# A change to a kernel

A Trainium2 kernel in raw Bass. Each change is traced through the code before it is run; then its result is given, and at the end why.

## The inputs

From the reference program:

~~~python
kernel_name = 'mk_prb_d1_jaxref_r4_a5697a'
_drawn_inputs = setup_inputs
def setup_inputs(seed: int=0):
    np.random.seed(seed)
    _w = jnp.asarray
    def _L0_attn_setup():
        import jax, jax.numpy as jnp
        import numpy as np
        DIM = 256
        B, N = (8, 1024)
        EPS = 1e-06
        key = jax.random.key(seed)
        k1, k2, k3, k4 = jax.random.split(key, 4)
        x = jax.random.normal(k1, (B, N, DIM), dtype=jnp.float32)
        s = 1.0 / np.sqrt(DIM)
        W_qkv = jax.random.uniform(k2, (3 * DIM, DIM), jnp.float32, -s, s)
        W_out = jax.random.uniform(k3, (DIM, DIM), jnp.float32, -s, s)
        b_out = jax.random.uniform(k4, (DIM,), jnp.float32, -s, s)
        return {'x': x, 'W_qkv': W_qkv, 'W_out': W_out, 'b_out': b_out}
    _L0_attn_in = _L0_attn_setup()
    def _L0_ffn_setup():
        import jax, jax.numpy as jnp
        import numpy as np
        B, T, C = (2, 128, 256)
        I = 1024
        E = 8
        K = 2
        key = jax.random.key(seed)
        ks = jax.random.split(key, 8)
        s = 0.02
        return {'x': jax.random.normal(ks[0], (B, T, C), jnp.float32), 'Wr1': jax.random.normal(ks[1], (C, C // 4), jnp.float32) * s, 'br1': jnp.zeros((C // 4,), jnp.float32), 'Wr2': jax.random.normal(ks[2], (C // 4, E), jnp.float32) * s, 'br2': jnp.zeros((E,), jnp.float32), 'Ws1': jax.random.normal(ks[3], (C, I), jnp.float32) * s, 'bs1': jnp.zeros((I,), jnp.float32), 'Ws2': jax.random.normal(ks[4], (I, C), jnp.float32) * s, 'bs2': jnp.zeros((C,), jnp.float32), 'We1': jax.random.normal(ks[5], (E, C, I), jnp.float32) * s, 'be1': jnp.zeros((E, I), jnp.float32), 'We2': jax.random.normal(ks[6], (E, I, C), jnp.float32) * s, 'be2': jnp.zeros((E, C), jnp.float32)}
    _L0_ffn_in = _L0_ffn_setup()
    _d = {'L0_attn_x': _L0_attn_in['x'], 'L0_attn_W_qkv': _L0_attn_in['W_qkv'], 'L0_attn_W_out': _L0_attn_in['W_out'], 'L0_attn_b_out': _L0_attn_in['b_out'], 'L0_ffn_Wr1': _L0_ffn_in['Wr1'], 'L0_ffn_br1': _L0_ffn_in['br1'], 'L0_ffn_Wr2': _L0_ffn_in['Wr2'], 'L0_ffn_br2': _L0_ffn_in['br2'], 'L0_ffn_Ws1': _L0_ffn_in['Ws1'], 'L0_ffn_bs1': _L0_ffn_in['bs1'], 'L0_ffn_Ws2': _L0_ffn_in['Ws2'], 'L0_ffn_bs2': _L0_ffn_in['bs2'], 'L0_ffn_We1': _L0_ffn_in['We1'], 'L0_ffn_be1': _L0_ffn_in['be1'], 'L0_ffn_We2': _L0_ffn_in['We2'], 'L0_ffn_be2': _L0_ffn_in['be2']}
    _x0 = _d['L0_attn_x']
    _d['L0_attn_x'] = jax.random.normal(jax.random.fold_in(jax.random.key(seed), 1), (8, 512, 256), dtype=_x0.dtype)
    del _x0
    return _d
def setup_inputs(seed=0):
    import zlib
    import numpy as np
    out = dict(_drawn_inputs(seed))
    spreads = {'L0_ffn_br1': (0.0, 0.1),
     'L0_ffn_br2': (0.0, 0.1),
     'L0_ffn_bs1': (0.0, 0.1),
     'L0_ffn_bs2': (0.0, 0.1),
     'L0_ffn_be1': (0.0, 0.35),
     'L0_ffn_be2': (0.0, 0.1)}
    factors = {'L0_attn_W_qkv': 3.697, 'L0_attn_W_out': 3.624}
    for name, (base, spread) in spreads.items():
        noise = np.random.default_rng([zlib.crc32(name.encode()), seed]).standard_normal(out[name].shape)
        drawn = base * np.exp(spread * noise) if base else spread * noise
        out[name] = jnp.asarray(drawn.astype(out[name].dtype))
    for name, factor in factors.items():
        out[name] = (out[name] * factor).astype(out[name].dtype)
    return out
~~~

## The kernel

This version passes the check below. Parts that the changes do not touch are left out, as marked.

~~~python
import concourse.bass as bass
from concourse import mybir
from contextlib import ExitStack
P = 128
ROWS, C, I, E = 4096, 256, 1024, 8
NB, SEQ = 8, 512
TB = SEQ // P
NG = ROWS // P
HID = C // 4
TILE = 256
NT = (2 * ROWS + E * (TILE - 1)) // TILE
NS = ROWS // TILE
N1 = NS // 2
N2 = N1 + NT
NALL = NT + NS
COLS = NT * 2
# ... lines 17 to 23 stand in the diff
LN_EPS, EPS = 1e-5, 1e-6
THREE = ((0, 0), (0, 1), (1, 0))
def build_program(nc, x, wts, wa, wr, br1, wr2, br2, b1, b2, bo, out):
    f32, f16, i32 = mybir.dt.float32, mybir.dt.float16, mybir.dt.int32
    ALU, ACT, AX = mybir.AluOpType, mybir.ActivationFunctionType, mybir.AxisListType
    ds = bass.ds
    SC = S_Q / (S_X * S_W)
    rows_d = nc.dram_tensor("rows_scratch", (ROWS, 2 * C), f16).ap()
    xT_d = nc.dram_tensor("rows_T_scratch", (NB, P, 4 * SEQ), f16).ap()
    base_d = nc.dram_tensor("base_scratch", (ROWS, C), f32).ap()
    ys_d = nc.dram_tensor("expert_out_scratch", (NT * TILE, C), f32).ap()
    x_v = x.rearrange("(b p t) c -> b p (t c)", b=NB, t=TB)
    base_v = base_d.rearrange("(b p t) c -> b p (t c)", b=NB, t=TB)
    rows_v = rows_d.rearrange("(b p t) c -> b p (t c)", b=NB, t=TB)
    xT_s = xT_d.rearrange("b p (s u n) -> u b p s n", s=4, u=2)
    base_s = base_d.rearrange("(b p u h) c -> u b p (h c)", b=NB, u=2, h=2)
    out_s = out.rearrange("(b p u h) c -> u b p (h c)", b=NB, u=2, h=2)
    ys_v = ys_d.rearrange("(j p h) c -> j p (h c)", p=P, h=2)
    ctx = ExitStack()
    with ctx:
        def sem(name):
            return ctx.enter_context(nc.semaphore(name))
        def sem2(name):
            return [sem(name + "_even"), sem(name + "_odd")]
        def sb(stack, name, shape, dt):
            return stack.enter_context(nc.sbuf_tensor(name, shape, dt))
        Wt = sb(ctx, "expert_weights", [P, NCH, 2, CHUNK], f16)
        stage = sb(ctx, "weight_stage", [P, 2, CHUNK], f32)
        xg = sb(ctx, "tile_rows", [P, 2, 2, 2 * C], f16)
        xt = sb(ctx, "tile_rows_T", [P, 2, 4, TILE], f16)
        list_i = sb(ctx, "list_rows", [P, COLS], i32)
        pos_i = sb(ctx, "places", [P, NG * 2], i32)
# ... lines 56 to 95 left out
        base_c = stage[:, :, 2 * C:4 * C]
        bob = yg[:, 0, 0, :]
        scratch = Wt[:, SCR:NCH, :, :].rearrange("p a s n -> p (a s n)")
# ... lines 99 to 133 left out
        before, ones = carve([P], f16), carve([P], f16)
        ranks = carve([NG + 1, E], f32)
        assert at[0] <= (NCH - SCR) * 2 * CHUNK
# ... lines 137 to 151 left out
        w_in, wo_in, w_hi, w_lo = sem2("weight_loaded"), sem2("opening_weight_loaded"), sem("weight_hi_done"), sem("weight_lo_done")
# ... lines 153 to 174 left out
        def chunk_of(c, part):
            return Wt[:, ds(c, 1), part, :].rearrange("p a n -> p (a n)")
        @block.sync
        def _(sp):
            def batch(v, b):
                return v[ds(b, 1)].rearrange("a p n -> (a p) n")
            def shared(v, g, u):
                return v[u, ds(g, 1)].rearrange("a p n -> (a p) n")
# ... lines 183 to 194 left out
                sp.dma_start(xs[:, q, :], batch(x_v, b)).then_inc(x_in[q], 16)
            def base_out(b, q):
                sp.wait_ge(n_d, b * 4 + 8)
                sp.dma_start(batch(base_v, b), xo[:, q, :]).then_inc(base_st[q], 16)
            def xo_load(b, q, g):
                sp.wait_ge(base_st[q], g * 16 + 16)
                sp.dma_start(xo[:, q, :], batch(x_v, b)).then_inc(xo_in[q], 16)
            def xT_out(b, q):
                sp.wait_ge(xth_d, b + 1)
                sp.wait_ge(xtl_d, b + 1)
                sp.dma_start(batch(xT_d, b), xT[:, q, :, :, :].rearrange("p s c n -> p (s c n)")).then_inc(xT_st[q], 16)
            for b in range(2):
                rows_out(b, b)
                x_load(b + 2, b)
            for b in range(2):
                xT_out(b, b)
            with sp.Fori(0, NB // 2 - 2) as g:
                for q in range(2):
                    b = g * 2 + q
                    rows_out(b + 2, q)
                    x_load(b + 4, q)
                    base_out(b, q)
                    xo_load(b + 2, q, g)
                    xT_out(b + 2, q)
            for b in (NB - 4, NB - 3):
                rows_out(b + 2, b % 2)
                base_out(b, b % 2)
                xo_load(b + 2, b % 2, b // 2)
                xT_out(b + 2, b % 2)
            sp.wait_ge(xT_st[0], 2 * 16)
            for u in range(2):
# ... lines 226 to 239 stand in the diff
                sp.wait_ge(y_ev, J + 1)
# ... lines 241 to 248 stand in the diff
                sp.wait_ge(xT_st[u], (NB // 2 + 1) * 16)
            rows_in(2, 1, 0)
# ... lines 251 to 261 stand in the diff
                sp.dma_start(ys_v[ds(j, 1)].rearrange("a p n -> (a p) n"), ysb[:, q, :]).then_inc(y_st[q], 16)
            def closing_rows(g, u):
                sp.wait_ge(up_ps, g * 8 + 4 * (N2 + u - 1))
                sp.dma_start(xt[:, 1 - u, :, :], xT_s[u, ds(g + N1 // 2, 1)].rearrange("a p s n -> (a p) s n")).then_inc(xs_in[1 - u], 16)
            with sp.Fori(0, NT // 2 - 1) as g:
                for q in range(2):
                    y_out(g, q)
            y_out(NT // 2 - 1, 0)
            closing_rows(0, 0)
            y_out(NT // 2 - 1, 1)
            closing_rows(0, 1)
            y_out(NT // 2, 0)
            def base_load(g, u):
                sp.dma_start(base_c[:, 1 - u, :], shared(base_s, g + N1 // 2, u)).then_inc(bs_in[1 - u], 16)
            def late_load(g, u):
                sp.dma_start(stage[:, u, 0:2 * C], shared(base_s, g, u)).then_inc(lt_in[u], 16)
            sp.wait_ge(w_lo, 2 + NCH)
            for u in range(2):
                sp.wait_ge(y_st[u], (N1 // 2 + 1) * 16)
            for u in range(2):
                base_load(0, u)
                late_load(0, u)
            def closing_out(g, u):
                sp.wait_ge(y_ev, g * 2 + (N2 + 3 + u))
                sp.dma_start(shared(out_s, g + N1 // 2, u), ysb[:, 1 - u, :]).then_inc(y_st[1 - u], 16)
            def late_out(g, u):
                sp.wait_ge(lt_d, g * 2 + (u + 3))
                sp.dma_start(shared(out_s, g, u), stage[:, u, 0:2 * C]).then_inc(lt_st[u], 16)
            def closing(g, u, rows_ahead=True):
                closing_out(g, u)
                if rows_ahead:
# ... lines 293 to 298 left out
            with sp.Fori(0, N1 // 2 - 2) as g:
# ... lines 300 to 302 left out
            closing(N1 // 2 - 2, 1, rows_ahead=False)
# ... lines 304 to 312 left out
        def _(pool):
            for q in range(2):
                pool.dma_start(stage[:, q, :], wa[q]).then_inc(w_in[q], 16)
# ... lines 316 to 343 left out
            count(tok, [[SEQ, NB], [1, TB], [0, 2]], base=-(ROWS // 2), by_partition=TB).then_inc(consts_up, 1)
            with pool.Fori(0, CH_OPEN // 2) as g:
                for q in range(2):
                    pool.wait_ge(w_lo, g * 2 + q + 1)
                    pool.dma_start(stage[:, q, :],
                                   wts[ds(g * 2 + q, 1)].rearrange("a p n -> (a p) n")).then_inc(w_in[q], 16)
            pool.wait_ge(n_d, NB * 4 + 4)
# ... lines 351 to 354 left out
            def gather(g, q):
                j = g * 2 + q
                pool.wait_ge(tr3_d, j + 1)
                pool.tensor_copy(idxc[:, q, :], list_i[:, ds(j * 2, 2)]).then_inc(idx_d, 1)
                for r in range(2):
                    pool.wait_ge(rows_st[r], (NB // 2 + 1) * 16)
# ... lines 361 to 365 left out
            with pool.Fori(0, NT // 2) as g:
# ... lines 367 to 369 left out
            def expert_rows(g, u, late):
                i = g * 2 + u
                pool.wait_ge(lt_d if late else cb_d, i + 1)
                pool.tensor_copy(idxy[:, u, late, :], pos_i[:, ds(i * 4 + (0 if late else 4 * N1), 4)]).then_inc(idy_d[late], 1)
# ... lines 374 to 380 left out
            with pool.Fori(0, N1 // 2) as g:
# ... lines 382 to 385 left out
        def _(act):
            A = nc.scalar.activation
            def split_hi(q, turn, dst, loaded=w_in):
                act.wait_ge(loaded[q], turn * 16 + 16)
                A(dst, stage[:, q, :], ACT.Copy, scale=S_W).then_inc(w_hi, 1)
# ... lines 391 to 396 left out
                A(xhl[:, q, :, 0, :], xn[:, :, :], ACT.Copy).then_inc(xhi_d, 1)
            def xT_hi(b, q, turn):
                act.wait_ge(tr_d, b * 2 + 1)
                act.wait_ge(xT_st[q], turn * 16 + 16)
                A(xT[:, q, 0, :, :].rearrange("p c n -> p (c n)"), bank16(KV_B[0]), ACT.Copy).then_inc(xth_d, 1)
            def router(b):
                act.wait_ge(hid_d, b + 1)
                A(rr[:, :], bank[N_B][0:HID, :], ACT.Relu, bias=br1s[:, 0:1], scale=1.0 / (S_X * S_W)).then_inc(r_d, 1)
            def xT_lo(b, q):
                act.wait_ge(tr_d, b * 2 + 2)
                A(xT[:, q, 1, :, :].rearrange("p c n -> p (c n)"), bank16(KV_B[1]), ACT.Copy).then_inc(xtl_d, 1)
            def q_part(b, h):
                act.wait_ge(q_ps, b * 2 + h + 1)
                A(qr[:, h, :], bank[Q_B[h]][:, :], ACT.Relu, scale=SC).then_inc(qr_d, 1)
                act.wait_ge(qr_d, b * 2 + h + 1)
                A(qs[:, 0, h, :], qr[:, h, :], ACT.Copy, bias=EPS * S_Q).then_inc(q_hi, 1)
            def kv_part(b, t):
                act.wait_ge(kv_ps, b * 4 + t + 1)
                A(kr[:, t % 2, :], bank[KV_B[t % 2]][:, 0:C], ACT.Relu, scale=SC).then_inc(kr_d, 1)
                A(vs[:, 0, t, :], bank[KV_B[t % 2]][:, C:2 * C], ACT.Copy, scale=SC)
                act.wait_ge(kr_d, b * 4 + t + 1)
                A(ks[:, 0, t, :], kr[:, t % 2, :], ACT.Copy, bias=EPS * S_Q).then_inc(kv_hi, 1)
            def kvT_hi(b):
                act.wait_ge(kt_ps, b + 1)
                A(kvT[:, 0, :, :], bank[KT_B][:, :].rearrange("p (h d) -> p h d", h=2), ACT.Copy,
                  scale=S_KV / (S_Q * S_Q)).then_inc(kt_hi, 1)
            def kvo_hi(b):
                act.wait_ge(ko_ps, b + 1)
                for h in range(2):
                    ins = A(kvo[:, 0, h, 0:C + 1], bank[KO_B[h]][:, 0:C + 1], ACT.Copy, scale=1.0 / S_W)
                ins.then_inc(ko_hi, 1)
# ... lines 428 to 451 stand in the diff
            A(Wr[:, 0, :, :], Wrf[:, :, :], ACT.Copy, scale=S_W).then_inc(wr_hi, 1)
            x_hi(0, 0, 0)
            split_hi(0, 0, Wa[:, 0, 0, :])
            xT_hi(0, 0, 0)
            xT_lo(0, 0)
            split_hi(1, 0, Wa[:, 1, 0, :])
            router(0)
            std(1, 1)
            for t in range(TB):
                kv_part(0, t)
                if t == 1:
                    x_hi(1, 1, 0)
            q_part(0, 0)
            xT_hi(1, 1, 0)
            xT_lo(1, 1)
            q_part(0, 1)
            with act.Fori(0, NB // 2 - 1) as g:
                for q in range(2):
                    batch(g * 2 + q, q, g)
            b = NB - 2
            kvT_hi(b)
            router(b + 1)
# ... lines 474 to 493 stand in the diff
                        act.wait_ge(up_ps, J * 4 + k + 1)
                        act.wait_ge(h_lo, J * 4 + k + 1)
                        for i in range(2):
                            ins = A(hb[:, k, i * TILE:(i + 1) * TILE], bank[UP_B[k]][:, i * TILE:(i + 1) * TILE], ACT.Silu,
                                    bias=b1s[:, ds(eb + (2 * k + i), 1)], scale=1.0 / (S_X * S_W))
                        ins.then_inc(h_d, 1)
                    if k > 0:
# ... lines 501 to 517 stand in the diff
            A(tb, tb, ACT.Exp).then_inc(rexp, 1)
            A(sm[:, 5, :], sm[:, 4, :], ACT.Exp).then_inc(rexp, 1)
# ... lines 520 to 535 stand in the diff
            silus(N1, 0, act.value_load(et[0:1, 2, 0:1], min_val=0, max_val=8 * E))
            def expert_tile(j, q):
                silus(j + N1, q, act.value_load(et[0:1, 2, ds(j, 1)], min_val=0, max_val=8 * E))
            with act.Fori(0, NT // 2 - 1) as g:
                for q in range(2):
                    j = g * 2 + (1 + q)
                    expert_tile(j, 1 - q)
                    rows_T(j + 1, q)
            expert_tile(NT - 2, 1)
            rows_T(NT - 1, 0)
            expert_tile(NT - 1, 0)
            with act.Fori(0, N1 // 2) as g:
                for u in range(2):
                    silus(g * 2 + (N2 + u), 1 - u, 0)
        @block.vector
        def _(dve):
            V = nc.vector
            steps = [0]
            def link(ins):
                steps[0] += 1
                ins.then_inc(chain, 1)
                dve.wait_ge(chain, steps[0])
            def split_lo(n, q, hi, lo):
# ... lines 559 to 567 stand in the diff
                    ins = V.bn_stats(st[:, q, t, :], xs[:, q, t * C:(t + 1) * C])
                ins.then_inc(stats_d, 1)
            def variance(b, q):
                dve.wait_ge(stats_d, b + 1)
                m0, v0, m1, v1 = (st[:, q, :, k] for k in (1, 2, 4, 5))
                V.tensor_tensor(mv[:, 0, :], m0, m1, ALU.add)
                V.tensor_tensor(mv[:, 1, :], m0, m1, ALU.subtract)
                V.tensor_tensor(mv[:, 2, :], v0, v1, ALU.add).then_inc(aggr_d, 1)
                dve.wait_ge(aggr_d, b * 2 + 1)
                V.tensor_scalar(mu[:, q, :], mv[:, 0, :], 0.5, None, ALU.mult)
                V.tensor_tensor(mv[:, 3, :], mv[:, 1, :], mv[:, 1, :], ALU.mult)
                V.tensor_scalar(mv[:, 4, :], mv[:, 2, :], 1.0 / C, LN_EPS, ALU.mult, ALU.add).then_inc(aggr_d, 1)
                dve.wait_ge(aggr_d, b * 2 + 2)
                V.scalar_tensor_tensor(out=ve[:, q, :], in0=mv[:, 3, :], scalar=0.25, in1=mv[:, 4, :],
                                       op0=ALU.mult, op1=ALU.add).then_inc(var_d, 1)
            def norm(b, q, first=False):
                def step(ins, k):
                    ins.then_inc(nw_d, 1)
                    dve.wait_ge(nw_d, b * 5 + k)
                dve.wait_ge(sd_d, b + 1)
                step(V.reciprocal(nw[:, 0, :], sd[:, q, :]), 1)
                step(V.tensor_tensor(nw[:, 1, :], nw[:, 0, :], nw[:, 0, :], ALU.mult), 2)
                step(V.tensor_tensor(nw[:, 2, :], nw[:, 1, :], ve[:, q, :], ALU.mult), 3)
                step(V.tensor_scalar(nw[:, 3, :], nw[:, 2, :], -0.5 * S_X, 1.5 * S_X, ALU.mult, ALU.add), 4)
                step(V.tensor_tensor(rs[:, q, :], nw[:, 0, :], nw[:, 3, :], ALU.mult), 5)
                if not first:
                    dve.wait_ge(xlo_d, b)
                for t in range(TB):
                    ins = V.tensor_scalar(xn[:, t, :], xs[:, q, t * C:(t + 1) * C], mu[:, q, t:t + 1],
                                          rs[:, q, t:t + 1], ALU.subtract, ALU.mult)
                ins.then_inc(xn_d, 1)
            def x_lo(b, q):
                dve.wait_ge(xhi_d, b + 1)
                V.tensor_tensor(xhl[:, q, :, 1, :], xn[:, :, :], xhl[:, q, :, 0, :], ALU.subtract).then_inc(xlo_d, 1)
            def logits(b):
                dve.wait_ge(lg_ps, b + 1)
                V.tensor_tensor(L[:, ds(b * TB, TB), :], bank[N_B][:, 0:TB * E].rearrange("p (t e) -> p t e", e=E),
                                br2s.rearrange("p (a e) -> p a e", a=1).to_broadcast([P, TB, E]), ALU.add).then_inc(lg_d, 1)
            def q_part(b, h):
                dve.wait_ge(q_hi, b * 2 + h + 1)
                V.scalar_tensor_tensor(out=qs[:, 1, h, :], in0=qr[:, h, :], scalar=EPS * S_Q, in1=qs[:, 0, h, :],
                                       op0=ALU.add, op1=ALU.subtract).then_inc(q_lo, 1)
            def kv_part(b, t):
                dve.wait_ge(kv_hi, b * 4 + t + 1)
                V.scalar_tensor_tensor(out=vs[:, 1, t, :], in0=bank[KV_B[t % 2]][:, C:2 * C], scalar=SC, in1=vs[:, 0, t, :],
                                       op0=ALU.mult, op1=ALU.subtract)
                V.scalar_tensor_tensor(out=ks[:, 1, t, :], in0=kr[:, t % 2, :], scalar=EPS * S_Q, in1=ks[:, 0, t, :],
                                       op0=ALU.add, op1=ALU.subtract).then_inc(kv_lo, 1)
            def kvT_lo(b):
                dve.wait_ge(kt_hi, b + 1)
                V.scalar_tensor_tensor(out=kvT[:, 1, :, :], in0=bank[KT_B][:, :].rearrange("p (h d) -> p h d", h=2),
                                       scalar=S_KV / (S_Q * S_Q), in1=kvT[:, 0, :, :],
                                       op0=ALU.mult, op1=ALU.subtract).then_inc(kt_lo, 1)
            def kvo_lo(b):
                dve.wait_ge(ko_hi, b + 1)
                for h in range(2):
                    ins = V.scalar_tensor_tensor(out=kvo[:, 1, h, 0:C + 1], in0=bank[KO_B[h]][:, 0:C + 1], scalar=1.0 / S_W,
                                                 in1=kvo[:, 0, h, 0:C + 1], op0=ALU.mult, op1=ALU.subtract)
                ins.then_inc(ko_lo, 1)
            def attend(b, q, turn, tiles=range(TB)):
                if tiles[0] == 0:
                    dve.wait_ge(xo_in[q], turn * 16 + 16)
                for t in tiles:
                    num = bank[N_B if t % 2 == 0 else KT_B]
                    dve.wait_ge(n_ps, b * 4 + t + 1)
                    V.tensor_scalar_add(zz[:, 0, t:t + 1], num[:, C:C + 1], EPS * S_Q * S_KV).then_inc(den_d, 1)
                    dve.wait_ge(den_d, b * 4 + t + 1)
                    V.reciprocal(zz[:, 1, t:t + 1], zz[:, 0, t:t + 1]).then_inc(z_d, 1)
                    dve.wait_ge(z_d, b * 4 + t + 1)
# ... lines 637 to 642 stand in the diff
                norm(b + 2, q)
                kv_part(b + 1, 0)
# ... lines 645 to 659 stand in the diff
            dve.wait_ge(wr_hi, 1)
            V.scalar_tensor_tensor(out=Wr[:, 1, :, :], in0=Wrf[:, :, :], scalar=S_W, in1=Wr[:, 0, :, :],
                                   op0=ALU.mult, op1=ALU.subtract).then_inc(wr_lo, 1)
            x_lo(0, 0)
            split_lo(0, 0, Wa[:, 0, 0, :], Wa[:, 0, 1, :])
            stats(1, 1, 0)
            split_lo(1, 1, Wa[:, 1, 0, :], Wa[:, 1, 1, :])
            variance(1, 1)
            norm(1, 1)
            for t in range(TB):
                kv_part(0, t)
                if t == 1:
                    logits(0)
                    x_lo(1, 1)
            for h in range(2):
                q_part(0, h)
            with dve.Fori(0, NB // 2 - 1) as g:
                for q in range(2):
                    batch(g * 2 + q, q, g)
            b = NB - 2
            kvT_lo(b)
            kv_part(b + 1, 0)
            kvo_lo(b)
# ... lines 683 to 703 stand in the diff
            def choose(best, mask, first_at):
                link(V.tensor_reduce(best, L, AX.X, ALU.max))
                link(V.tensor_tensor(ta, L, over_e(best), ALU.is_equal))
                link(V.scalar_tensor_tensor(out=ta, in0=ta, scalar=-float(E), in1=iota_e, op0=ALU.mult, op1=ALU.add))
                link(V.tensor_reduce(first_at, ta, AX.X, ALU.min))
                link(V.tensor_tensor(mask, ta, over_e(first_at), ALU.is_equal))
            def choices():
                dve.wait_ge(lg_d, NB)
                dve.wait_ge(consts_up, 3)
                choose(m1, M1, a1)
                link(V.tensor_tensor(tb, L, over_e(m1), ALU.subtract))
                link(V.scalar_tensor_tensor(out=L, in0=M1, scalar=-1e30, in1=L, op0=ALU.mult, op1=ALU.add))
                choose(m2, M2, a2)
                V.tensor_tensor(d2, m2, m1, ALU.subtract).then_inc(dif_d, 1)
                V.tensor_tensor(cx[:, 0:NG, :], M1, M2, ALU.add).then_inc(cx_d, 1)
            def gates():
                dve.wait_ge(rexp, 2)
                link(V.tensor_reduce(tmp, tb, AX.X, ALU.add))
                link(V.reciprocal(z, tmp))
                link(V.tensor_tensor(g2, x2, z, ALU.mult))
                V.tensor_tensor(dd, g2, z, ALU.subtract).then_inc(dif_d, 1)
                dve.wait_ge(rexp, 3)
                link(V.tensor_scalar_add(den, uu, 1.0))
                link(V.reciprocal(wc[:, :, 0], den))
                link(V.tensor_tensor(wc[:, :, 1], uu, wc[:, :, 0], ALU.mult))
            def places():
                link(V.tensor_tensor(cmp_m, ranks[:, NG, :].rearrange("p (e a) -> p e a", a=1).to_broadcast([P, E, 16]),
                                     iota_m, ALU.is_gt))
                link(V.tensor_reduce(cum[:, 0, E:2 * E], cmp_m, AX.X, ALU.add))
                for k, (s, d) in zip((1, 2, 4), ((0, 1), (1, 2), (2, 0))):
                    link(V.tensor_tensor(cum[:, d, E:2 * E], cum[:, s, E:2 * E], cum[:, s, E - k:2 * E - k], ALU.add))
                link(V.tensor_tensor(cmp_j, iota_j,
# ... lines 736 to 743 left out
                for s, mask in enumerate((M1, M2)):
                    link(V.tensor_tensor(ta, mask, tb, ALU.mult))
                    link(V.tensor_reduce(posf[:, :, s], ta, AX.X, ALU.add))
                link(V.tensor_copy(pos_i[:, :], posf.rearrange("p g s -> p (g s)")))
                link(V.tensor_scalar(pint[:, 0, :], pos_i[:, :], 1, P - 1, ALU.logical_shift_right, ALU.bitwise_and))
                link(V.tensor_scalar(pint[:, 1, :], pos_i[:, :], 8, 1, ALU.logical_shift_right, ALU.logical_shift_left))
                link(V.tensor_scalar(pint[:, 2, :], pos_i[:, :], 1, None, ALU.bitwise_and))
                link(V.tensor_copy(prow, pint[:, 0, :]))
                V.tensor_tensor(pcol, pint[:, 1, :], pint[:, 2, :], ALU.add).then_inc(route_d, 1)
            def ramp(r, n):
                return r.rearrange("p (a n) -> p a n", a=1).to_broadcast([P, 4 * TB, n])
            def pairs(v, m, n):
                return v[:, ds(m * (4 * TB), 4 * TB)].rearrange("p (k a) -> p k a", a=1).to_broadcast([P, 4 * TB, n])
            def columns_equal(m):
                dve.wait_ge(tab_ps, m + 1)
                V.tensor_tensor(oh[:, :, P:], ramp(iota_c, COLS), pairs(pcol, m, COLS), ALU.is_equal).then_inc(eq_d, 1)
            def columns_rows(m):
                dve.wait_ge(eq_d, m + 1)
                V.tensor_tensor(oh[:, :, P:], oh[:, :, P:], pairs(tok, m, COLS), ALU.mult).then_inc(oh_d, 1)
            def partitions_equal(m):
                V.tensor_tensor(oh[:, :, 0:P], ramp(iota_p, P), pairs(prow, m, P), ALU.is_equal).then_inc(oh_d, 1)
            def h_parts(J, q):
                for k in range(4):
                    dve.wait_ge(h_hi, J * 4 + k + 1)
                    V.scalar_tensor_tensor(out=hs[:, q, 1, 2 * k:2 * k + 2, :].rearrange("p i n -> p (i n)"), in0=hb[:, k, :],
                                           scalar=S_H, in1=hs[:, q, 0, 2 * k:2 * k + 2, :].rearrange("p i n -> p (i n)"),
                                           op0=ALU.mult, op1=ALU.subtract).then_inc(h_lo, 1)
            def y_rows(J, q, turn, addend):
                dve.wait_ge(y_ps, J + 1)
                dve.wait_ge(y_st[q], turn * 16 + 16)
                V.scalar_tensor_tensor(out=ysb[:, q, :].rearrange("p (h c) -> p h c", h=2),
# ... lines 775 to 792 stand in the diff
                shared_out(J, q, g)
# ... lines 794 to 801 stand in the diff
            shared_out(0, 0, 0)
            chunks(0)
            h_parts(2, 0)
            dve.wait_ge(rank_d, 1)
            V.tensor_copy(ranks.rearrange("p g e -> p (g e)"), bank[R_B][:, 0:(NG + 1) * E]).then_inc(rank_read, 1)
            dve.wait_ge(rank_read, 1)
            chunks(1)
# ... lines 809 to 823 stand in the diff
            V.tensor_tensor(b2b[:, 0, :], b2b[:, 0, :], bob, ALU.add).then_inc(bsum_done, 1)
            dve.wait_ge(bsum_done, 1)
            h_parts(N1, 0)
            def expert_tile(g, q):
                j = g * 2 + q
                h_parts(j + (N1 + 1), 1 - q)
                ev = dve.value_load(et[0:1, 0, ds(j, 1)], min_val=0, max_val=E)
                y_rows(j + N1, q, g + N1 // 2, b2b[:, ds(ev, 1), :].to_broadcast([P, 2, C]))
            with dve.Fori(0, NT // 2) as g:
                for q in range(2):
                    expert_tile(g, q)
            expert_tile(NT // 2, 0)
            def weigh(dst, u, late, f4, s):
                for h in range(2):
                    half_row = dst[:, h * C:(h + 1) * C]
                    ins = V.scalar_tensor_tensor(out=half_row, in0=gathered(u, late)[:, 2 * h + s, :],
                                                 scalar=wc[:, :, :].rearrange("p g s -> p (g s)")[:, ds(f4 + (2 * h + s), 1)],
                                                 in1=half_row, op0=ALU.mult, op1=ALU.add)
                return ins
            def halves(rows):
                return rows.rearrange("p (h c) -> p h c", h=2)
            shared_b2 = b2b[:, 0:1, :].to_broadcast([P, 2, C])
            def late_tile(g, u):
                i = g * 2 + u
                dve.wait_ge(lt_in[u], g * 16 + 16)
                late = stage[:, u, 0:2 * C]
                V.tensor_tensor(halves(late), halves(late), shared_b2, ALU.add).then_inc(lt, 1)
                dve.wait_ge(lt, i * 2 + 1)
                dve.wait_ge(yg_in[2 * u + 1], g * 64 + 64)
                weigh(late, u, 1, i * 4, 0).then_inc(lt, 1)
                dve.wait_ge(lt, i * 2 + 2)
# ... lines 855 to 869 left out
            with dve.Fori(0, N1 // 2 - 1) as g:
# ... lines 871 to 880 left out
        def _(pe):
# ... lines 882 to 971 left out
            pe.wait_ge(w_lo, 2)
# ... lines 973 to 979 left out
            with pe.Fori(0, NB // 2 - 1) as g:
                for q in range(2):
                    batch(g * 2 + q, q, True)
            batch(NB - 2, 0, False)
# ... lines 984 to 990 left out
            def up(J, q, e4, first=False, pairs=range(4)):
                for k in pairs:
                    if not first:
                        pe.wait_ge(h_d, J * 4 + (k - 3))
                    for i in range(2):
                        col = (2 * k + i) * P
                        for n, (c, a, m) in enumerate(cam):
                            ins = mm(bank[UP_B[k]][:, i * TILE:(i + 1) * TILE],
                                     Wt[:, ds(e4 + c, 1), a, col:col + P].rearrange("p a n -> p (a n)"),
# ... lines 1000 to 1004 left out
            def expert_up(j, q):
                e4 = pe.value_load(et[0:1, 1, ds(j, 1)], min_val=0, max_val=CE * E)
# ... lines 1007 to 1011 left out
            def down(J, q, e4):
                pe.wait_ge(h_lo, J * 4 + 8)
                pe.wait_ge(y_ev, J + 1)
                for h in range(2):
                    for n, (i, a, m) in enumerate((i, a, m) for i in range(8) for a, m in THREE):
                        ins = mm(bank[Y_B[q]][:, h * C:(h + 1) * C], hs[:, q, a, i, h * P:(h + 1) * P],
                                 Wt[:, ds(e4 + (2 + i // 4), 1), m, i % 4 * C:(i % 4 + 1) * C].rearrange("p a n -> p (a n)"),
                                 start=(n == 0), stop=(n == 23))
                ins.then_inc(y_ps, 1)
            def expert_of(j):
                return pe.value_load(et[0:1, 1, ds(j, 1)], min_val=0, max_val=CE * E)
            b = NB - 1
            kvT_product(b)
            pe.wait_ge(w_lo, 2 + CE)
            opening_up(0, 0, 0, first=True, pairs=(0,))
            kvo_product(b)
            opening_up(0, 0, 0, first=True, pairs=(1,))
            num_product(b, range(TB), False)
            opening_up(0, 0, 0, first=True, pairs=(2, 3))
# ... lines 1031 to 1039 left out
            def list_product(m, first=False, last=False):
                pe.wait_ge(oh_d, m * 2 + 2)
                for k in range(4 * TB):
                    ins = mm(bank[R_B][:, 0:COLS], oh[:, k, 0:P], oh[:, k, P:], start=(first and k == 0),
                             stop=(last and k == 4 * TB - 1))
# ... lines 1045 to 1053 left out
            list_product(0, first=True)
            with pe.Fori(2, N1 // 2 - 1) as g:
# ... lines 1056 to 1060 left out
            list_product(3, last=True)
# ... lines 1062 to 1067 left out
            pe.wait_ge(w_lo, 2 + NCH)
            pe.wait_ge(route_d, 1)
            expert_up(0, 0)
            def expert_down(j, q):
                down(j + N1, q, pe.value_load(et[0:1, 1, ds(j, 1)], min_val=0, max_val=CE * E))
            with pe.Fori(0, NT // 2 - 1) as g:
# ... lines 1074 to 1085 left out
            with pe.Fori(0, N1 // 2 - 1) as g:
# ... lines 1087 to 1093 left out
def kernel(L0_attn_x, L0_attn_W_qkv, L0_attn_W_out, L0_attn_b_out, L0_ffn_Wr1, L0_ffn_br1, L0_ffn_Wr2, L0_ffn_br2,
# ... lines 1095 to 1104 left out
    arrays = {
        "x": a["L0_attn_x"].reshape(ROWS, C),
        "wts": np.concatenate([w1, w2], 1).reshape(NCH, P, CHUNK),
# ... lines 1108 to 1123 left out
~~~

## The check

Each version is built for the chip and then run in the instruction-level simulator with its race detector on. The run must end, and the outputs must be finite and agree with the reference within bounds. A version can fail by a data race, a semaphore race, a deadlock, NaN or inf, wrong values, a read of memory that it has not written, or a refusal by the build. The simulator fills memory that was never written with NaN and refuses most reads of bytes that still belong to an earlier tile.

## Change 1, to the kernel above

~~~diff
--- before.py
+++ after.py
@@ -17,7 +17,9 @@
 CHUNK = 1024
 CE = 4
 NCH = (E + 1) * CE
-CH_OPEN = NCH - 2 * N1
+CB = 3
+CH_OPEN = CB * NB
+PAIRS = (NCH - CH_OPEN) // 2
 WARM = 44
 SCR = 24
 S_X, S_W, S_Q, S_KV, S_H = 256.0, 256.0, 64.0, 0.125, 64.0
@@ -226,14 +228,14 @@
                 sp.dma_start(xt[:, u, :, :], xT_s[u, 0]).then_inc(xs_in[u], 16)
             for b in (NB - 2, NB - 1):
                 base_out(b, b % 2)
-            def chunks(J):
+            def chunks(pair):
                 for i in range(2):
-                    sp.wait_ge(w_lo, J * 2 + (CH_OPEN + 1 + i))
-                    sp.dma_start(stage[:, i, :], wts[ds(J * 2 + (CH_OPEN + i), 1)].rearrange("a p n -> (a p) n")).then_inc(wo_in[i], 16)
+                    sp.wait_ge(w_lo, pair * 2 + (CH_OPEN + 1 + i))
+                    sp.dma_start(stage[:, i, :], wts[ds(pair * 2 + (CH_OPEN + i), 1)].rearrange("a p n -> (a p) n")).then_inc(wo_in[i], 16)
             def rows_in(f, g, q):
                 sp.wait_ge(up_ps, f * 4 - 4)
                 sp.dma_start(xt[:, q, :, :], xT_s[q, ds(g, 1)].rearrange("a p s n -> (a p) s n")).then_inc(xs_in[q], 16)
-            def opening(g, q, rows_ahead=True, chunks_ahead=True):
+            def opening(g, q, rows_ahead=True, pair=None):
                 J = g * 2 + q
                 if rows_ahead:
                     rows_in(J + 3, g + (3 + q) // 2, 1 - q)
@@ -241,8 +243,8 @@
                 sp.wait_ge(base_st[0], NB // 2 * 16)
                 sp.wait_ge(base_st[1], NB // 2 * 16)
                 sp.dma_start(base_o[:, q, :], shared(base_s, g, q)).then_inc(bs_in[q], 16)
-                if chunks_ahead:
-                    chunks(J + 1)
+                if pair is not None:
+                    chunks(pair)
                 sp.wait_ge(y_ev, J + 3)
                 sp.dma_start(shared(base_s, g, q), ysb[:, q, :]).then_inc(y_st[q], 16)
             for u in range(2):
@@ -251,11 +253,11 @@
             chunks(0)
             with sp.Fori(0, N1 // 2 - 2) as g:
                 for q in range(2):
-                    opening(g, q)
+                    opening(g, q, pair=g * 2 + (q + 1))
             opening(N1 // 2 - 2, 0)
             opening(N1 // 2 - 2, 1, rows_ahead=False)
-            opening(N1 // 2 - 1, 0, rows_ahead=False)
-            opening(N1 // 2 - 1, 1, rows_ahead=False, chunks_ahead=False)
+            opening(N1 // 2 - 1, 0, rows_ahead=False, pair=PAIRS - 1)
+            opening(N1 // 2 - 1, 1, rows_ahead=False)
             def y_out(g, q):
                 j = g * 2 + q
                 sp.wait_ge(y_ev, j + (N1 + 3))
@@ -428,24 +430,26 @@
             def rows_T(j, q):
                 act.wait_ge(tr3_d, j + 3)
                 A(xt[:, q, :, :].rearrange("p s n -> p (s n)"), bank16(T_B), ACT.Copy).then_inc(xt_d, 1)
-            def chunk(b, i):
-                split_hi(i % 2, b + (1 + i // 2), chunk_of(b * 2 + i, 0))
+            def chunk(g, q, i):
+                c = CB * q + i
+                split_hi(c % 2, g * CB + (1 + c // 2), chunk_of(g * (2 * CB) + c, 0))
             def batch(b, q, g):
                 kvT_hi(b)
                 router(b + 1)
                 std(b + 2, q)
                 kv_part(b + 1, 0)
                 kvo_hi(b)
+                chunk(g, q, 0)
                 kv_part(b + 1, 1)
+                kv_part(b + 1, 2)
                 x_hi(b + 2, q, g + 1)
-                kv_part(b + 1, 2)
-                chunk(b, 0)
                 kv_part(b + 1, 3)
-                chunk(b, 1)
+                chunk(g, q, 1)
                 q_part(b + 1, 0)
                 xT_hi(b + 2, q, g + 1)
                 xT_lo(b + 2, q)
                 q_part(b + 1, 1)
+                chunk(g, q, 2)
             act.preload_act_table(ACT.Sqrt)
             std(0, 0)
             act.wait_ge(small_in, 80)
@@ -474,20 +478,20 @@
             kv_part(b + 1, 0)
             kvo_hi(b)
             kv_part(b + 1, 1)
-            chunk(b, 0)
+            chunk(b // 2, 0, 0)
             kv_part(b + 1, 2)
-            chunk(b, 1)
+            chunk(b // 2, 0, 1)
             kv_part(b + 1, 3)
             for h in range(2):
                 q_part(b + 1, h)
-            chunk(b, 2)
+            chunk(b // 2, 0, 2)
             b = NB - 1
             kvT_hi(b)
-            chunk(b, 1)
+            chunk(b // 2, 1, 0)
             kvo_hi(b)
-            chunk(b, 2)
+            chunk(b // 2, 1, 1)
             act.preload_act_table(ACT.Silu)
-            chunk(b, 3)
+            chunk(b // 2, 1, 2)
             def silus(J, q, eb):
                 for k in range(5):
                     if k < 4:
@@ -501,17 +505,11 @@
                         act.wait_ge(h_d, J * 4 + k)
                         A(hs[:, q, 0, 2 * k - 2:2 * k, :].rearrange("p i n -> p (i n)"), hb[:, k - 1, :],
                           ACT.Copy, scale=S_H).then_inc(h_hi, 1)
-            def opening(g, q):
-                J = g * 2 + q
-                silus(J + 1, 1 - q, 0)
-                opening_chunks(J)
-            def opening_chunks(J):
+            def opening_chunks(pair):
                 for i in range(2):
-                    split_hi(i, J, chunk_of(J * 2 + (CH_OPEN + i), 0), wo_in)
+                    split_hi(i, pair, chunk_of(pair * 2 + (CH_OPEN + i), 0), wo_in)
             act.wait_ge(n_d, NB * 4 + 4)
             silus(0, 0, 0)
-            for i in (4, 5):
-                chunk(b, i)
             silus(1, 1, 0)
             act.preload_act_table(ACT.Exp)
             act.wait_ge(dif_d, 1)
@@ -520,16 +518,14 @@
             act.wait_ge(dif_d, 2)
             A(sm[:, 9, :], sm[:, 8, :], ACT.Exp, scale=0.5).then_inc(rexp, 1)
             act.preload_act_table(ACT.Silu)
-            opening_chunks(0)
-            silus(2, 0, 0)
-            opening_chunks(1)
-            with act.Fori(1, N1 // 2 - 1) as g:
-                for q in range(2):
-                    opening(g, q)
+            for J in range(PAIRS - 2):
+                opening_chunks(J)
+                silus(J + 2, J % 2, 0)
+            silus(N1 - 2, 0, 0)
             act.wait_ge(tab_ps, 5)
-            opening_chunks(N1 - 2)
+            opening_chunks(PAIRS - 2)
             silus(N1 - 1, 1, 0)
-            opening_chunks(N1 - 1)
+            opening_chunks(PAIRS - 1)
             rows_T(0, 0)
             rows_T(1, 1)
             act.wait_ge(route_d, 1)
@@ -559,9 +555,9 @@
                 dve.wait_ge(w_hi, n + 1)
                 V.scalar_tensor_tensor(out=lo, in0=stage[:, q, :], scalar=S_W, in1=hi,
                                        op0=ALU.mult, op1=ALU.subtract).then_inc(w_lo, 1)
-            def chunk(b, i):
-                c = b * 2 + i
-                split_lo(c + 2, i % 2, chunk_of(c, 0), chunk_of(c, 1))
+            def chunk(g, q, i):
+                c = g * (2 * CB) + (CB * q + i)
+                split_lo(c + 2, (CB * q + i) % 2, chunk_of(c, 0), chunk_of(c, 1))
             def stats(b, q, turn):
                 dve.wait_ge(x_in[q], turn * 16 + 16)
                 for t in range(TB):
@@ -637,6 +633,7 @@
                     V.scalar_tensor_tensor(out=xo[:, q, t * C:(t + 1) * C], in0=num[:, 0:C], scalar=zz[:, 1, t:t + 1],
                                            in1=xo[:, q, t * C:(t + 1) * C], op0=ALU.mult, op1=ALU.add).then_inc(n_d, 1)
             def batch(b, q, g):
+                chunk(g, q, 0)
                 stats(b + 2, q, g + 1)
                 kvT_lo(b)
                 variance(b + 2, q)
@@ -645,15 +642,15 @@
                 kvo_lo(b)
                 kv_part(b + 1, 1)
                 logits(b + 1)
-                x_lo(b + 2, q)
                 kv_part(b + 1, 2)
                 attend(b, q, g, (0, 1))
+                x_lo(b + 2, q)
                 kv_part(b + 1, 3)
+                chunk(g, q, 1)
                 attend(b, q, g, (2, 3))
-                chunk(b, 0)
                 q_part(b + 1, 0)
-                chunk(b, 1)
                 q_part(b + 1, 1)
+                chunk(g, q, 2)
             stats(0, 0, 0)
             variance(0, 0)
             norm(0, 0, first=True)
@@ -683,21 +680,21 @@
             kv_part(b + 1, 1)
             logits(b + 1)
             kv_part(b + 1, 2)
-            chunk(b, 0)
             attend(b, 0, b // 2, (0, 1))
+            chunk(b // 2, 0, 0)
             kv_part(b + 1, 3)
             attend(b, 0, b // 2, (2, 3))
-            chunk(b, 1)
+            chunk(b // 2, 0, 1)
             for h in range(2):
                 q_part(b + 1, h)
-            chunk(b, 2)
+            chunk(b // 2, 0, 2)
             b = NB - 1
             kvT_lo(b)
-            chunk(b, 1)
+            chunk(b // 2, 1, 0)
             kvo_lo(b)
-            chunk(b, 2)
             attend(b, 1, b // 2)
-            chunk(b, 3)
+            chunk(b // 2, 1, 1)
+            chunk(b // 2, 1, 2)
             def over_e(small):
                 return small.rearrange("p (g a) -> p g a", a=1).to_broadcast([P, NG, E])
             m1, a1, m2, a2, d2, x2, z, g2, dd, uu, den, tmp = (sm[:, k, :] for k in range(12))
@@ -775,18 +772,19 @@
                                        in0=bank[Y_B[q]][:, :].rearrange("p (h c) -> p h c", h=2),
                                        scalar=1.0 / (S_H * S_W), in1=addend,
                                        op0=ALU.mult, op1=ALU.add).then_inc(y_ev, 1)
-            def chunks(J):
+            def chunks(pair):
                 for i in range(2):
-                    c = J * 2 + (CH_OPEN + i)
+                    c = pair * 2 + (CH_OPEN + i)
                     split_lo(c + 2, i, chunk_of(c, 0), chunk_of(c, 1))
             def shared_out(J, q, turn):
                 dve.wait_ge(bs_in[q], turn * 16 + 16)
                 y_rows(J, q, turn, base_o[:, q, :].rearrange("p (h c) -> p h c", h=2))
-            def opening(g, q, m, last=False):
+            def opening(g, q, m, pair=None, last=False):
                 J = g * 2 + q
                 h_parts(J + 1, 1 - q)
                 columns_equal(m)
-                chunks(J)
+                if pair is not None:
+                    chunks(pair)
                 columns_rows(m)
                 if last:
                     partitions_equal(m)
@@ -794,8 +792,6 @@
                 if not last:
                     partitions_equal(m)
             h_parts(0, 0)
-            for i in (4, 5):
-                chunk(b, i)
             choices()
             h_parts(1, 1)
             gates()
@@ -809,15 +805,15 @@
             places()
             dve.wait_ge(route_d, 1)
             shared_out(1, 1, 0)
-            opening(1, 0, 0)
-            opening(1, 1, 1)
+            opening(1, 0, 0, pair=2)
+            opening(1, 1, 1, pair=3)
             opening(2, 0, 2)
             opening(2, 1, 3, last=True)
             dve.wait_ge(tab_ps, 5)
             V.tensor_scalar_add(list_i[:, :], bank[R_B][:, 0:COLS], float(ROWS // 2)).then_inc(list_d, 1)
-            chunks(N1 - 2)
+            chunks(PAIRS - 2)
             h_parts(N1 - 1, 1)
-            chunks(N1 - 1)
+            chunks(PAIRS - 1)
             shared_out(N1 - 2, 0, N1 // 2 - 1)
             shared_out(N1 - 1, 1, N1 // 2 - 1)
             dve.wait_ge(b2_in, 32)
~~~

### Trace

1. The diff, hunk by hunk.
   - Constants: `CH_OPEN` becomes `CB * NB`, and `PAIRS` is new.
   - Sync: `chunks(pair)` replaces `chunks(J)`, touching `stage`, `wo_in` and `w_lo`. The `opening` calls pass a pair or none.
   - Scalar `chunk(g, q, i)`: new index and turn on `w_in`. In `batch`, three chunks replace two and `x_hi` moves.
   - Scalar tail: batches NB-2 and NB-1 take three chunks each, and `chunk` 4 and 5 are removed.
   - Scalar `opening_chunks(pair)` and its loop are re-laid.
   - Vector `chunk(g, q, i)`: new index for `split_lo`. In `batch`, `chunk(g, q, 0)` goes first, `x_lo` moves, and two more chunks follow.
   - Vector tail, `chunks(pair)` and `opening(..., pair)` are re-laid.

2. Constants. NT = (8192 + 2040) // 256 = 39, NS = 16, N1 = 8, NCH = 36. The old `CH_OPEN` was 36 - 16 = 20. The new one is 3 * 8 = 24, so `PAIRS` = (36 - 24) // 2 = 6. Chunks 0 to 23 fall in the attention phase and 24 to 35 in six pairs. Every chunk is covered once: batches 0 to 5 give g*6 + 3q + i = 0 to 17, batch 6 gives 18 to 20, and batch 7 gives 21 to 23.

3. Do slot and turn on `w_in` agree with the loader? The gpsimd loop runs `pool.Fori(0, CH_OPEN // 2)`, twelve trips, loading chunk n into `stage[:, n % 2]` after `w_lo >= n + 1`. The scalar side uses slot c % 2 and turn g*3 + 1 + c // 2 with local c.
   - First, chunk 0: slot 0, `w_in[0] >= 32`, the second increment after the opening `wa` load.
   - Middle, g=1, q=1, i=0: local c = 3, global 9, slot 1, turn 5, so `w_in[1] >= 96`. Slot 1 has had `wa`, then chunks 1, 3, 5, 7, 9: six loads, 96.
   - Last, g=3, q=1, i=2: global 23, slot 1, turn 12, threshold 208. Loads are 1 + 12 = 13, giving 208.
   The counts match.

4. Does the hand-over to the sync loader hold? `chunks(0)` waits for `w_lo >= 25` and then 26. `split_lo(n)` leaves `w_lo` at n + 1 with n = c + 2, so 25 means chunk 22 (slot 0) is done and 26 means chunk 23 (slot 1). The last pair, 5, waits for 35 and 36, after chunks 32 and 33. The pairs issued on sync are 0; then 1 to 4 from the loop over g = 0, 1; then `PAIRS - 1` = 5. Scalar takes 0 to 3 in the loop, then 4 and 5. Vector takes 0, 1, 2, 3, 4, 5. These sequences agree.

5. Wait order inside the new `batch`, first trip, b=0, q=0, g=0. The vector queue now starts with `chunk(g, q, 0)`, which is `split_lo(2, 0, ...)`, and its first line is `dve.wait_ge(w_hi, n + 1)`, so `w_hi >= 3`. Which increments of `w_hi` exist by then? Before its loop scalar runs `split_hi(0, 0, Wa...)` and `split_hi(1, 0, Wa...)`, giving 2. The third comes from scalar's `chunk(0, 0, 0)`, whose place is:
   `kvT_hi(b)`, `router(b + 1)`, `std(b + 2, q)`, `kv_part(b + 1, 0)`, `kvo_hi(b)`, `chunk(g, q, 0)`.

6. Can scalar reach that chunk while vector stands at its head wait? `std(2, 0)` comes first. Its body is among the left-out lines, but vector's `norm` waits for `sd_d >= b + 1` and then takes `V.reciprocal(nw[:, 0, :], sd[:, q, :])`, while `variance` ends by writing `ve[:, q, :]` with `.then_inc(var_d, 1)`. So `std` is the square root of the variance that `variance(b + 2, q)` produces. Before the loop vector has run only `variance(0, 0)` and `variance(1, 1)`. `variance(2, 0)` stands behind `chunk(0, 0, 0)` in vector's own queue. Vector waits for scalar's chunk, scalar's chunk stands behind `std(2, 0)`, and `std(2, 0)` needs vector's `variance(2, 0)`.

7. Does the cycle depend only on that unseen wait in `std`? A second path leads to the same place. Scalar's `kvo_hi(0)` begins `act.wait_ge(ko_ps, b + 1)`, so `ko_ps >= 1`. The product behind `ko_ps` uses the split `kvT`, whose low half is written by vector's `kvT_lo(b)` with `kt_lo`. In the new vector `batch`, `kvT_lo(b)` follows both the chunk and `stats`. The tensor-side wait is left out, but a product without that low half would be racing. Both paths close on vector's first instruction of the loop.

8. Could a queue pass the blocked wait? The Trainium skill's page "TensorE: Matmul & The Clock Gate" states that ScalarE and VectorE are strict FIFO; only TensorE pulls weight loads ahead. `dve.wait_ge` also stands in the one instruction stream of its engine, so `stats`, `kvT_lo` and `variance` cannot run past it. In the old order vector's chunks came after `attend(b, q, g, (2, 3))`, behind `variance`, `kvT_lo` and `kvo_lo`, so they were not a head wait. The data supply is not at fault: `w_in[0]` reaches 32 because gpsimd needs only `w_lo >= 1`.

9. Other moved items. `x_lo(b + 2, q)` waits for `xhi_d`, raised by `x_hi`, which scalar issues after `kv_part(b + 1, 2)`. Vector issues `x_lo` after its own `kv_part(b + 1, 2)` and before `kv_part(b + 1, 3)`, so this pairing adds no cycle by itself. In the tail, vector's `chunk(3, 0, 0)` follows `kv_part(b + 1, 2)`, and scalar's precedes that part. That order can advance.

10. Scratch overlay. `scratch = Wt[:, SCR:NCH, ...]` starts at chunk 24, and `ranks` is carved from it. The first pair used to be 20 and 21; it is now 24 and 25, and pair 1 is 26 and 27, both split on vector before `places()`. Scalar's high half of 24 also comes before any semaphore tied to `base_st` or `places()`. Is live data hit? The offsets lie in left-out lines, so this stays a possible race or corruption. It would come only after the attention phase.

11. Weighing. The overlay risk is possible but unproved, and it lies far later in the run. The cycle of steps 5 to 8 is met in the first trip of the attention loop, on every schedule: vector holds at `w_hi >= 3` with the value at 2, and scalar holds at `std(2, 0)` for a variance queued behind that wait. The expected first failure is a deadlock.

Verdict before the run: it deadlocks (chance of passing: 3 in 100).

### Result

The version deadlocked.

~~~text
DeadlockException: Deadlock detected!
simulate(): machine quiescent with 41 timeline(s) still parked — deadlock:
  core 0 I-3264: parked on SemWait { wait: SyncWait { sync_type: semaphore, id: 145, ant_name: Some("kvT_lo_done"), wait_mode: sem_ge_reg, wait_value: None, wait_reg: Some("PE_tmp_3261") }, receive_overhead_ns: 29 }
  core 0 I-3281: pa
~~~

## Trying a fix

Steps 5 to 8 found this fault. The printed line has PE parked on `kvT_lo_done`, raised by vector's `kvT_lo(b)` behind the head `chunk(g, q, 0)`; the rest is cut. The repair is to place that chunk behind `kvo_lo(b)`, where scalar has it.

~~~diff
--- before.py
+++ after.py
@@ -634,5 +634,4 @@
                                            in1=xo[:, q, t * C:(t + 1) * C], op0=ALU.mult, op1=ALU.add).then_inc(n_d, 1)
             def batch(b, q, g):
-                chunk(g, q, 0)
                 stats(b + 2, q, g + 1)
                 kvT_lo(b)
@@ -641,4 +640,5 @@
                 kv_part(b + 1, 0)
                 kvo_lo(b)
+                chunk(g, q, 0)
                 kv_part(b + 1, 1)
                 logits(b + 1)
~~~

Vector now supplies `kvT_lo`, the variance and `kvo_lo` before it waits for scalar's chunk, and scalar reaches that chunk right after `kvo_hi`. Chunk indices, slots and counts stay the same. Two risks remain: `x_lo` now stands behind `attend` tiles 0 and 1, whose place on the tensor queue is left out, and pairs 0 and 1 write chunks 24 to 27 inside `scratch` before `places()`. The overlay is the heavier one. Chance of passing: 56 in 100.

The patched version passed the check.

The run confirms that moving the chunk closes the deadlock; the patched version was not run on a chip. The patch cures the fault and adds no wait. It gives up only the chunk's place at the head of vector's `batch`. Moving scalar's `chunk(g, q, 0)` to the head of its own `batch` would also break the cycle, but was not run. Neither forecast risk failed the check; both rest on left-out lines.

## Why change 1 failed

The rule is that nothing passes a head wait whose increment depends on later work of the same queue. It comes from the code's waits and from the strict FIFO order of ScalarE and VectorE that step 8 takes from the Trainium skill. Before the change, the chunks' place behind `attend` protected these lines. A chip would hang as well (not run), since the cycle lies in the kernel's own waits.

The trace in hindsight. The forecast was right. Steps 5 to 7 decided it, and the message confirms the `kvT_lo` link in the second path of step 7; the waits at which scalar and vector stood are not in the printed part. Step 6 rested on the left-out body of `std`, step 7 on left-out tensor lines, of which the message shows the wait on `kvT_lo`. Step 10 has one false statement: scalar's high half of 24 comes "before any semaphore tied to `base_st`". It waits on `wo_in`, whose load sync issues after its `xo_load` calls, the last of which waits for `base_st` >= 48. The overlay doubt of step 10 did not show: the patched version leaves the early pairs where they were and passed the check, though the carved offsets stay unseen. The counts in steps 2 to 4 hold when recounted: 39 tiles, 24 early chunks, 6 pairs, thresholds 96 and 208.

To carry over. When a wait for another in-order engine's result is moved earlier in a queue, list everything that engine issues before the awaited increment, and check that none of it, directly or through a third engine, needs work now queued behind the moved wait.
